# A change to a kernel

A Trainium2 kernel in raw Bass. Each change is traced through the code before it is run; then its result is given, and at the end why.

## The inputs

From the reference program:

~~~python
kernel_name = 'mk_metaformer_d1_conv_nhwc1024_r4_0f139f'
~~~

The reference program's inputs, by name, type and shape:

~~~text
x: float32 [8, 16, 16, 256]
L0_conv_Wq: float32 [256, 256]
L0_conv_bq: float32 [256]
L0_conv_Wk: float32 [256, 256]
L0_conv_bk: float32 [256]
L0_conv_Wv: float32 [256, 256]
L0_conv_bv: float32 [256]
L0_conv_Wo: float32 [256, 256]
L0_conv_bo: float32 [256]
L0_conv_sigma: float32 [1]
L0_ffn_wg: float32 [256, 8]
L0_ffn_w1: float32 [8, 256, 1024]
L0_ffn_w2: float32 [8, 1024, 256]
~~~

## The kernel

This version passes the check below. Parts that the changes do not touch are left out, as marked.

~~~python
import numpy as np
from contextlib import ExitStack
import concourse.bass as bass
from concourse import mybir
B, HH, WW, D = 8, 16, 16, 256
TB = HH * WW
N = B * TB
P = 128
DC = D // P
NT = N // P
E, F = 8, 1024
CAP = N // E
FC = F // P
EPS_C, EPS_T = 1e-6, 1e-5
COL_TOK, COL_GATE, COL_NMR, COL_RSTD = D, D + 1, D + 2, D + 3
RW = D + 4
# ... lines 17 to 22 stand in the diff
def shape_constants():
    p = np.arange(P)
    k = np.arange(P)
    kk = np.arange(TB)
    same_row = (p[:, None] // WW) == (k[None, :] // WW)
    dist_row = np.where(same_row, (p[:, None] % WW - k[None, :] % WW) ** 2, 0)
# ... lines 29 to 31 left out
    rank = np.tile(E - np.arange(E), (P, 2))
    off_row, off_col = np.where(same_row, 0, OFF), np.where(same_col, 0, OFF)
    table = np.concatenate([upper, dist_row, off_row, *dist_col, off_col, rank], 1).astype(np.float32)
# ... lines 35 to 38 left out
TABLE_W = 3 * P + 3 * TB + 2 * E
def wait_apart(eng, sem, value, passed):
    wait(eng, sem, value)
    eng.sem_inc(passed, 1)
def wait(eng, sem, value):
    if isinstance(value, int) and value <= 0:
        return
    eng.wait_ge(sem, value)
class Chain:
    def __init__(self, eng, sem):
        self.eng, self.sem, self.n = eng, sem, 0
# ... lines 50 to 52 left out
    def done(self, instruction=None):
        if instruction is not None:
            self.mark(instruction)
        self.eng.wait_ge(self.sem, self.n)
def build(nc, x, Wq, bq, Wk, bk, Wv, bv, Wo, bo, sigma, wg, w1, w2, tables_in, eye, tokens, slots, out):
    f32, f32r, bf16, i32, u32 = mybir.dt.float32, mybir.dt.float32r, mybir.dt.bfloat16, mybir.dt.int32, mybir.dt.uint32
    ALU, ACT, AX = mybir.AluOpType, mybir.ActivationFunctionType, mybir.AxisListType
    ctx = ExitStack()
    with ctx:
        def sb(name, shape, dt=f32):
            return ctx.enter_context(nc.sbuf_tensor(name, shape, dt))
        def bank(name):
            return ctx.enter_context(nc.psum_tensor(name, [P, 512], f32))
        def sem(name):
            return ctx.enter_context(nc.semaphore(name))
# ... lines 68 to 71 left out
        rank = table[:, 3 * P + 3 * TB:TABLE_W].rearrange("p (a b) -> p a b", a=2)
        ident_sb = sb("ident", [P, P])
        ident = ident_sb[:, :]
        token = sb("token", [P, NT], i32)
        ones = sb("ones", [P, P], bf16)
        w1_in_sb, w2_in_sb = sb("w1_in_sb", [P, DC, F]), sb("w2_in_sb", [P, FC, D])
# ... lines 78 to 81 left out
        bo_sb = sb("bo_sb", [P, D])
# ... lines 83 to 86 left out
        a_high, a_low = (sb(f"a_{n}", [P, DC, D], f32r) for n in ("high", "low"))
# ... lines 88 to 92 left out
        obias = sb("obias", [P, D])
        scrap = sb("scrap", [P, 1])
        minus_half = sb("minus_half", [P, NT])
        sl_sb = sb("sl", [P, NT * RW])
        sl = sl_sb[:, :].rearrange("p (t r) -> p t r", t=NT)
        x_sb = sl_sb[:, 0:NT * D].rearrange("p (t d) -> p t d", t=NT)
# ... lines 99 to 101 left out
        xn = sb("xn", [P, 2, D])
        xb = [sb(f"xb{j}", [P, 2, D]) for j in range(2)]
# ... lines 104 to 106 left out
        x_logit = sb("x_logit", [P, 2, E])
        pre_logit = [sb(f"pre_logit{j}", [P, 2, E]) for j in range(2)]
        s_row, s_col = sb("s_row", [P, 2, P]), sb("s_col", [P, 2, TB])
        ntop = sb("ntop", [P, 2, 2])
        e_row, e_col = sb("e_row", [P, 2, P]), sb("e_col", [P, 2, TB])
# ... lines 112 to 129 stand in the diff
        w1_high, w1_low = ([sb(f"w1_{n}{j}", [P, DC, F], f32r) for j in range(2)] for n in ("high", "low"))
        w2_high, w2_low = ([sb(f"w2_{n}{j}", [P, FC, D], f32r) for j in range(2)] for n in ("high", "low"))
        h_high, h_low = ([sb(f"h_{n}{j}", [P, FC, CAP], f32r) for j in range(2)] for n in ("high", "low"))
        y = [sb(f"y{j}", [P, 2, D]) for j in range(2)]
        goal = [sb(f"goal{j}", [P, 2], i32) for j in range(2)]
# ... lines 135 to 142 left out
        ps_wgsum, ps_qbias, ps_obias, ps_ow = bank_pT[:, 0:E], bank_pT[:, E:E + DC], ps_o[:, 1, 0:D], ps_o[:, 1, D:VW]
# ... lines 144 to 148 left out
        const_in, eye_in, weights_in, wv_in, small_in, wg_in, token_in = (sem(n) for n in (
            "const_in", "eye_in", "weights_in", "wv_in", "small_in", "wg_in", "token_in"))
        bq_in, rows_in = sem("bq_in"), sem("rows_in")
        x_in = [sem(f"x_in{j}") for j in range(len(X_GROUPS))]
        w1_in, w2_in = sem("w1_in"), sem("w2_in")
# ... lines 154 to 161 stand in the diff
        wide_ready = sem("wide_ready")
        setup_step = sem("setup_step")
        fold_a, fold_wo, fold_m = sem("fold_a"), sem("fold_wo"), sem("fold_m")
        qbias_made, wgsum_made, wo_wgc_made, obias_made = (sem(n) for n in ("qbias_made", "wgsum_made", "wo_wgc_made", "obias_made"))
        a_high_ready, a_ready, wo_ready, m_high_ready, m_ready, b_ready = (sem(n) for n in (
            "a_high_ready", "a_ready", "wo_ready", "m_high_ready", "m_ready", "b_ready"))
        wgc_ready, wo_wgc_ready, qbias_ready = sem("wgc_ready"), sem("wo_wgc_ready"), sem("qbias_ready")
        var_ready, rstd_ready, nmr_ready, std_ready = (sem(n) for n in ("var_ready", "rstd_ready", "nmr_ready", "std_ready"))
# ... lines 170 to 177 left out
        o_made, x2_ready = sem("o_made"), sem("x2_ready")
        o_first_made = sem("o_first_made")
        var2_ready, rstd2_ready = sem("var2_ready"), sem("rstd2_ready")
        shifted_ready, lexp_ready = sem("shifted_ready"), sem("lexp_ready")
        chosen_ready, count_made, count_read, slot_ready = (sem(n) for n in ("chosen_ready", "count_made", "count_read", "slot_ready"))
        token_ready = sem("token_ready")
        attn_step, norm_step, place_step = sem("attn_step"), sem("norm_step"), sem("place_step")
# ... lines 185 to 192 left out
        out_view = out_rows.rearrange("(t p) d -> p t d", p=P)
# ... lines 194 to 198 left out
        def pairs(eng, first, last, body):
            assert (last - first) % 2 == 1
            with eng.Fori(0, (last - first + 1) // 2) as turn:
                for step in range(2):
                    n = first + step
                    body(turn + n // 2, n % 2)
        def peeled(n, body, **how):
            body(n // 2, n % 2, **how)
# ... lines 207 to 221 stand in the diff
                a, b = X_GROUPS[g]
                sp.dma_start(x_sb[:, a:b, :], x_view[:, a:b, :]).then_inc(x_in[g], 16)
            sp.dma_start(wk_sb, matrix(Wk)).then_inc(weights_in, 16)
            load_x(0)
            load_x(1)
# ... lines 227 to 230 left out
                for columns, b in ((bv_sb, bv), (bo_cols, bo)):
                    sp.dma_start(columns[:, :], b.rearrange("(c p) -> p c", p=P)).then_inc(small_in, 16)
            sp.dma_start(table_in[:, :], tables_in).then_inc(const_in, 16)
            load_x(2)
            sp.dma_start(w1_in_sb[:, :, :], w1_view[0]).then_inc(w1_in, 16)
# ... lines 236 to 258 stand in the diff
                sp.dma_start(sl[:, bass.ds(4 * k + 2 * j, 2), :], slots_view[:, bass.ds(4 * k + 2 * j, 2), :]).then_inc(slots_in[j], 16)
            peeled(0, load_slots)
            peeled(1, load_slots)
            sp.wait_ge(w1_split, 2)
            sp.dma_start(w1_in_sb[:, :, :], w1_view[2]).then_inc(w1_in, 16)
            sp.wait_ge(w2_split, 1)
            sp.dma_start(w2_in_sb[:, :, :], w2_view[1]).then_inc(w2_in, 16)
            pairs(sp, 2, E - 1, load_slots)
            sp.sem_inc(y_free, 2)
            def load_weights(k, j, w1_too=True):
# ... lines 269 to 275 left out
                sp.sem_inc(y_free, 1)
            pairs(sp, 2, E - 3, load_weights)
# ... lines 278 to 282 left out
        def _(pool):
            nc.gpsimd.memset(empty[:, :], 0.0).then_inc(token_ready, 1)
            pool.wait_ge(token_ready, 1)
            nc.gpsimd.memset(empty[:, COL_TOK:COL_TOK + 1].bitcast(i32), NOWHERE).then_inc(empty_ready, 1)
            nc.gpsimd.dma_start(sigma_sb[:, :], sigma[None, :].to_broadcast([P, 1])).then_inc(rows_in, 16)
            nc.gpsimd.dma_start(bo_sb[:, :], bo[None, :].to_broadcast([P, D])).then_inc(rows_in, 16)
            def first_rstd(g):
                a, b = X_GROUPS[g]
# ... lines 291 to 293 left out
                nc.gpsimd.tensor_tensor(nmr[:, a:b], minus_mean[:, a:b], rstd[:, a:b], ALU.mult).then_inc(nmr_ready, 1)
                nc.gpsimd.tensor_tensor(std[:, a:b], var_eps[:, a:b], rstd[:, a:b], ALU.mult).then_inc(std_ready, 1)
# ... lines 296 to 301 left out
            nc.gpsimd.tensor_tensor(bo_wide[:, :, :], bo_cols_wide, ones_wide[:, :].unsqueeze(1).to_broadcast([P, DC, P]),
                                    ALU.mult).then_inc(wide_ready, 1)
# ... lines 304 to 306 left out
            nc.gpsimd.tensor_tensor(w1_low[0][:, :, :], w1_in_sb[:, :, :], w1_high[0][:, :, :].bitcast(f32), ALU.subtract).then_inc(w1_split, 1)
            first_rstd(4)
            pool.wait_ge(b_ready, 1)
            def rstd2(k, j):
                pool.wait_ge(var2_ready, 2 * k + j + 1)
                nc.gpsimd.tensor_tensor(row_of(k, j)[:, :, COL_RSTD], var_eps2[:, :], minus_half[:, 0:2], ALU.pow).then_inc(rstd2_ready, 1)
            def scatter_rows(k, j, tiles=range(2)):
                if 0 in tiles:
                    wait_apart(pool, slot_ready, 2 * k + j + 1, pool_passed)
                for t in tiles:
# ... lines 317 to 323 stand in the diff
                elif not second:
                    rstd2(k - 1, j)
                nc.gpsimd.tensor_tensor(xb[j][:, :, :], x_sb[:, bass.ds(4 * k + 2 * j, 2), :],
                                        obias[:, None, :].to_broadcast([P, 2, D]), ALU.add).then_inc(xb_ready, 1)
                if last:
                    rstd2(k - 1, j)
                if second and not first:
# ... lines 331 to 333 left out
                if not second:
                    scatter_rows(k - 1, j)
                elif not first:
                    pool.wait_ge(slots_empty, 16)
            def split_w2(n, j):
                for part in range(2):
                    pool.wait_ge(w2_high_ready, 2 * n + part + 1)
# ... lines 341 to 355 stand in the diff
                for c in range(2):
                    if last or c == 0:
                        wait_apart(pool, y_ready[j], k + 1 + c, pool_passed)
                    nc.gpsimd.indirect_dma_start(
                        out_rows, bass.IndirectOffsetOnAxis(ap=goal[j][:, c:c + 1].bitcast(u32), axis=0),
# ... lines 361 to 364 left out
            pairs(pool, 0, E - 3, expert)
            peeled(E - 2, expert)
            peeled(E - 1, scatter_y, last=True)
        @block.tensor
        def _(pe):
# ... lines 370 to 373 left out
            def three_passes(out_ap, stationary, moving, last="moving", before_last=None):
                n = len(stationary)
                for c in range(n):
                    (a_h, a_l), (b_h, b_l) = stationary[c], moving[c]
                    second = (a_h, b_l) if last == "stationary" else (a_l, b_h)
                    nc.tensor.matmul(out_ap, a_h, b_h, start=c == 0, stop=False)
                    nc.tensor.matmul(out_ap, *second, start=False, stop=False)
                if before_last:
                    before_last()
                for c in range(n):
                    (a_h, a_l), (b_h, b_l) = stationary[c], moving[c]
                    third = (a_l, b_h) if last == "stationary" else (a_h, b_l)
# ... lines 386 to 389 left out
            def transpose_x(k, j):
                i = 2 * k + j
                pe.wait_ge(xn_ready, i + 1)
                wait(pe, xT_ready, i)
                for t in range(2):
                    for c in range(DC):
                        step = nc.tensor.transpose(ps_xT[:, c, t * P:(t + 1) * P], xn[:, t, c * P:(c + 1) * P], ident)
                step.then_inc(xT_made, 1)
            def query(k, j):
                i = 2 * k + j
                pe.wait_ge(xT_high_ready, i + 1)
                wait(pe, q_ready, i)
                for d in range(DC):
                    step = three_passes(ps_q[:, d, :], [(a_high[:, c, chunk[d]], a_low[:, c, chunk[d]]) for c in range(DC)],
                                        [(xT_high[j][:, c, :], xT_low[j][:, c, :]) for c in range(DC)],
                                        before_last=(lambda: pe.wait_ge(xT_ready, i + 1)) if d == 0 else None)
                step.then_inc(q_made, 1)
            def scores(k, j):
# ... lines 408 to 410 left out
                for t in range(2):
                    step = three_passes(ps_s[:, t, :], [(qT_high[:, c, chunk[t]], qT_low[:, c, chunk[t]]) for c in range(DC)],
                                        [(xT_high[j][:, c, :], xT_low[j][:, c, :]) for c in range(DC)], last="stationary",
                                        before_last=(lambda: pe.wait_ge(q_ready, i + 1)) if t == 0 else None)
                step.then_inc(s_made, 1)
            def values(k, j):
                i = 2 * k + j
                wait(pe, x_logit_ready, i)
                for t in range(2):
                    step = three_passes(ps_v[:, t, 0:MW], [(xT_high[j][:, c, chunk[t]], xT_low[j][:, c, chunk[t]]) for c in range(DC)],
                                        [(m_high[:, c, :], m_low[:, c, :]) for c in range(DC)])
                step.then_inc(v_made, 1)
            def transpose_prob(k, j):
                i = 2 * k + j
                pe.wait_ge(prob_ready, i + 1)
                wait(pe, pT_ready, i)
                pe.wait_ge(count_read, i + 1)
                for t in range(2):
                    for c in range(2):
                        step = nc.tensor.transpose(ps_pT[:, c, t * P:(t + 1) * P], prob[:, t, c * P:(c + 1) * P], ident)
                step.then_inc(pT_made, 1)
            def attention_out(k, j, t):
                i = 2 * k + j
# ... lines 434 to 439 stand in the diff
                    step = nc.tensor.matmul(ps_o[:, t, 0:VW], pT[:, c, t * P:(t + 1) * P], v_sb[j][:, c, :], start=c == 0, stop=c == 1)
                if t == 1:
                    step.then_inc(o_made, 1)
                elif isinstance(k, int) and i == B - 1:
                    step.then_inc(o_first_made, 1)
            def counts(k, j):
                pe.wait_ge(chosen_ready, 2 * k + j + 1)
                nc.tensor.matmul(ps_count[:, 0, :], upper, chosen[:, 0, :], start=True, stop=False)
                nc.tensor.matmul(ps_count[:, 0, :], ones[:, :], before[j][:, :], start=False, stop=True)
                nc.tensor.matmul(ps_count[:, 1, :], upper, chosen[:, 1, :], start=True, stop=False)
# ... lines 450 to 474 stand in the diff
                step.then_inc(wo_wgc_made, 1)
            def fold_values():
                pe.wait_ge(wo_ready, 1)
                pe.wait_ge(wo_wgc_ready, 1)
                pe.wait_ge(wv_in, 16)
# ... lines 480 to 507 left out
            step.then_inc(fold_wo, 1)
            pe.wait_ge(bq_in, 16)
            pe.wait_ge(wgc_ready, 1)
            for d in range(DC):
                step = product(ps_qbias[:, d:d + 1], wk_sb, bq_sb[:, :].unsqueeze(2), chunk[d], whole)
            step.then_inc(qbias_made, 1)
# ... lines 514 to 522 stand in the diff
            peeled(B - 1, attention_out, t=1)
            peeled(B - 1, counts)
            def gather_T(k, j):
                e = 2 * k + j
                pe.wait_ge(xs_ready, e + 1)
                for t in range(2):
# ... lines 529 to 543 left out
            def expert_out(k, j, last=False):
# ... lines 545 to 547 left out
                for t in range(2):
                    own = slice(t * P, (t + 1) * P)
                    step = three_passes(ps_y_last[t] if last else ps_y[j][:, t, :],
                                        [(h_high[j][:, f, own], h_low[j][:, f, own]) for f in range(FC)],
                                        [(w2_high[j][:, f, :], w2_low[j][:, f, :]) for f in range(FC)])
                    if last or t == 1:
# ... lines 554 to 563 left out
            pairs(pe, 0, E - 3, expert)
            peeled(E - 2, expert, two_on=False)
            pe.wait_ge(y_ready[1], E // 2 - 1)
            peeled(E - 1, expert_out, last=True)
        @block.scalar
        def _(act):
# ... lines 570 to 572 left out
            def normalised_x(k, j):
                i = 2 * k + j
                wait(act, xT_made, i)
                for t in range(2):
                    r = 4 * k + 2 * j + t
                    step = nc.scalar.activation(xn[:, t, :], x_sb[:, bass.ds(r, 1), :], ACT.Identity,
                                                scale=rstd[:, bass.ds(r, 1)], bias=nmr[:, bass.ds(r, 1)])
                step.then_inc(xn_ready, 1)
            act.wait_ge(ones_ready, 1)
            nc.scalar.activation(scrap[:, :], ones_wide[:, 0:1], ACT.Exp)
            act.wait_ge(nmr_ready, 1)
            peeled(0, normalised_x)
# ... lines 585 to 587 left out
            def query(k, j):
                i = 2 * k + j
                act.wait_ge(q_made, i + 1)
                for d in range(DC):
                    step = nc.scalar.activation(qT_high[:, d, :], ps_q[:, d, :], ACT.Identity, bias=qbias[:, d:d + 1])
                step.then_inc(q_high_ready, 1)
            def transposed_prob(k, j):
                act.wait_ge(pT_made, 2 * k + j + 1)
                wait(act, o_made, 2 * k + j)
                nc.scalar.activation(pT[:, :, :], ps_pT, ACT.Copy).then_inc(pT_ready, 1)
            def exponentials(k, j):
                for t in range(2):
                    act.wait_ge(top_ready, 4 * (2 * k + j) + 2 * t + 2)
                    nc.scalar.activation(e_col[:, t, :], s_col[:, t, :], ACT.Exp, bias=ntop[:, t, 0:1], scale=-1.0, accum_out=esum[:, t:t + 1])
                    step = nc.scalar.activation(e_row[:, t, :], s_row[:, t, :], ACT.Exp, bias=ntop[:, t, 1:2], scale=-1.0, accum_out=esum[:, 2 + t:3 + t])
                step.then_inc(e_ready, 1)
            def values(k, j):
                act.wait_ge(v_made, 2 * k + j + 1)
                wait(act, pre_ready, 2 * k + j)
                nc.scalar.activation(v_sb[j][:, :, :], ps_v[:, :, 0:VW], ACT.Copy).then_inc(v_ready, 1)
                for t in range(2):
                    step = nc.scalar.activation(x_logit[:, t, :], ps_v[:, t, VW:MW], ACT.Copy, scale=std[:, bass.ds(4 * k + 2 * j + t, 1)])
                step.then_inc(x_logit_ready, 1)
            def gate_exp(k, j):
                i = 2 * k + j
# ... lines 613 to 640 stand in the diff
                for part in range(2):
                    half = slice(part * parts, (part + 1) * parts)
                    nc.scalar.activation(high[j][:, half, :], raw[:, half, :], ACT.Copy).then_inc(ready, 1)
            def split_w1(n, j):
                split_w(w1_high, w1_in, w1_in_sb, w1_high_ready, n, j)
# ... lines 646 to 648 left out
            nc.scalar.activation(a_high[:, :, :], ps_q, ACT.Copy, scale=-1.0).then_inc(a_high_ready, 1)
            peeled(0, transposed_x)
            act.wait_ge(fold_wo, 1)
            nc.scalar.activation(woT[:, :, 0:D], ps_s, ACT.Copy).then_inc(wo_ready, 1)
            act.wait_ge(nmr_ready, 2)
            peeled(1, normalised_x)
            act.wait_ge(qbias_ready, 1)
            peeled(0, query)
            def values_high():
                act.wait_ge(wgc_ready, 1)
                nc.scalar.activation(m_high[:, :, VW:MW], wgc[:, :, :], ACT.Copy)
# ... lines 660 to 666 stand in the diff
            act.dma_start(out_view[:, NT - 2:NT, :], row_last[:, :, 0:D]).then_inc(x2_stored_last, 16)
            peeled(B - 1, gate_exp)
            split_w2(0, 0)
            def gathered_T(k, j):
                act.wait_ge(gT_made, 2 * k + j + 1)
# ... lines 672 to 689 left out
            pairs(act, 0, E - 3, expert)
            peeled(E - 2, expert, two_on=False)
        @block.vector
        def _(dve):
            setup = Chain(dve, setup_step)
            nc.vector.memset(ones_wide[:, :], 1.0).then_inc(ones_ready, 1)
            dve.sem_inc(count_read, 2)
# ... lines 697 to 699 left out
            def first_norm(g):
                a, b = X_GROUPS[g]
# ... lines 702 to 708 left out
                nc.vector.tensor_scalar(minus_mean[:, a:b], mean_var[:, a:b, 0], -1.0, None, ALU.mult)
                nc.vector.tensor_scalar(var_eps[:, a:b], mean_var[:, a:b, 1], EPS_C, None, ALU.add).then_inc(var_ready, 1)
            def low_part(low, exact, high):
                return nc.vector.tensor_tensor(low, exact, high.bitcast(f32), ALU.subtract)
# ... lines 713 to 715 left out
            def query_low(k, j):
                dve.wait_ge(q_high_ready, 2 * k + j + 1)
                for d in range(DC):
                    step = nc.vector.scalar_tensor_tensor(qT_low[:, d, :], ps_q[:, d, :], qbias[:, d:d + 1],
                                                          qT_high[:, d, :].bitcast(f32), ALU.add, ALU.subtract)
                step.then_inc(q_ready, 1)
            def masks():
                dve.wait_ge(const_in, 16)
                dve.wait_ge(rows_in, 32)
                setup.mark(nc.vector.tensor_tensor(decay[:, 0:1], sigma_sb[:, :], sigma_sb[:, :], ALU.mult))
                setup.done()
                setup.done(nc.vector.reciprocal(decay[:, 1:2], decay[:, 0:1]))
                setup.done(nc.vector.tensor_scalar(decay[:, 0:1], decay[:, 1:2], 0.5, None, ALU.mult))
                setup.mark(nc.vector.scalar_tensor_tensor(mask_row[:, :], dist_row, decay[:, 0:1], off_row, ALU.mult, ALU.add))
                setup.mark(nc.vector.scalar_tensor_tensor(halves(mask_col[:, :]), halves(dist_col), decay[:, 0:1],
                                                          off_col.unsqueeze(1).to_broadcast([P, 2, TB]), ALU.mult, ALU.add))
# ... lines 732 to 734 left out
            setup.done(nc.vector.scalar_tensor_tensor(wgc[:, :, :], ps_wgsum.unsqueeze(1).to_broadcast([P, DC, E]), -1.0 / D,
                                                      wg_sb[:, :, :], ALU.mult, ALU.add))
            dve.sem_inc(wgc_ready, 1)
            dve.wait_ge(a_high_ready, 1)
            nc.vector.scalar_tensor_tensor(a_low[:, :, :], ps_q, -1.0, a_high[:, :, :].bitcast(f32), ALU.mult, ALU.subtract).then_inc(a_ready, 1)
            peeled(0, x_low)
            dve.wait_ge(qbias_made, 1)
            nc.vector.tensor_scalar(qbias[:, :], ps_qbias, -1.0, None, ALU.mult).then_inc(qbias_ready, 1)
            dve.wait_ge(wo_wgc_made, 1)
            nc.vector.tensor_copy(woT[:, :, D:VW], ps_wo_wgc).then_inc(wo_wgc_ready, 1)
            masks()
            first_norm(2)
            peeled(0, query_low)
            first_norm(3)
            def values_low():
                dve.wait_ge(m_high_ready, 1)
                low_part(m_low[:, :, VW:MW], wgc[:, :, :], m_high[:, :, VW:MW])
                low_part(m_low[:, :, 0:VW], ps_v[:, :, 0:VW], m_high[:, :, 0:VW]).then_inc(m_ready, 1)
            setup.done()
            def bias_rows():
                dve.wait_ge(obias_made, 1)
                setup.mark(nc.vector.tensor_copy(ow[:, :], ps_ow))
                nc.vector.tensor_tensor(obias[:, :], ps_obias, bo_sb[:, :], ALU.add).then_inc(b_ready, 1)
            def maxima(k, j):
                def column(t):
                    nc.vector.tensor_tensor_reduce(
                        out=s_col[:, t, :], in0=ps_s[:, t, :], in1=mask_col[:, t * TB:(t + 1) * TB], scale=1.0,
                        scalar=3e38, op0=ALU.add, op1=ALU.min, accum_out=ntop[:, t, 0:1]).then_inc(top_ready, 1)
                def own_row(t):
                    nc.vector.tensor_tensor_reduce(
                        out=s_row[:, t, :], in0=ps_s[:, t, t * P:(t + 1) * P], in1=mask_row[:, :], scale=1.0,
                        scalar=3e38, op0=ALU.add, op1=ALU.min, accum_out=ntop[:, t, 1:2]).then_inc(top_ready, 1)
                wait_apart(dve, s_made, 2 * k + j + 1, dve_passed)
                for t in range(2):
                    column(t)
                    own_row(t)
# ... lines 771 to 774 left out
            def probabilities(k, j):
# ... lines 776 to 778 left out
                for t in range(2):
                    nc.vector.tensor_scalar(prob[:, t, :], e_col[:, t, :], einv[:, t:t + 1], None, ALU.mult).then_inc(attn_step, 1)
                for t in range(2):
                    own = prob[:, t, t * P:(t + 1) * P]
                    dve.wait_ge(attn_step, 3 * i + 2 + t)
                    step = nc.vector.scalar_tensor_tensor(own, e_row[:, t, :], einv[:, 2 + t:3 + t], own, ALU.mult, ALU.add)
                step.then_inc(prob_ready, 1)
            def wide(a):
                return a.unsqueeze(2).to_broadcast([P, 2, E])
            def residual(k, j):
# ... lines 789 to 796 stand in the diff
            def shift_logits(k, j):
                i = 2 * k + j
                start = 9 * i
                dve.wait_ge(norm_step, start + 1)
                nc.vector.tensor_reduce(lmax[:, :], logit[:, :, :], axis=AX.X, op=ALU.max).then_inc(norm_step, 1)
# ... lines 802 to 808 stand in the diff
                nc.vector.bn_stats(stats2[:, 1, :], row_of(k, j)[:, 1, 0:D]).then_inc(norm_step, 1)
# ... lines 810 to 816 stand in the diff
                nc.vector.tensor_reduce(rmax[:, :], ranked[:, :, :], axis=AX.X, op=ALU.max).then_inc(norm_step, 1)
                dve.wait_ge(norm_step, start + 8)
                nc.vector.tensor_scalar(var_eps2[:, :], mean_var2[:, :, 1], EPS_T, None, ALU.add).then_inc(var2_ready, 1)
                dve.wait_ge(norm_step, start + 9)
                nc.vector.tensor_tensor(chosen[:, :, :], rank, wide(rmax[:, :]), ALU.is_equal).then_inc(chosen_ready, 1)
            def place(k, j):
# ... lines 823 to 825 left out
                nc.vector.tensor_tensor(counted[:, :, :], ps_count, chosen[:, :, :], ALU.mult).then_inc(count_read, 1)
# ... lines 827 to 830 left out
                nc.vector.scalar_tensor_tensor(row_of(k, j)[:, :, COL_NMR], mean_var2[:, :, 0], -1.0, row_of(k, j)[:, :, COL_RSTD],
                                               ALU.mult, ALU.mult).then_inc(place_step, 1)
                dve.wait_ge(place_step, start + 2)
                nc.vector.tensor_scalar(over[:, :], loc[:, :], float(CAP), float(NOWHERE), ALU.is_gt, ALU.mult).then_inc(place_step, 1)
                nc.vector.scalar_tensor_tensor(place_of[:, :], rmax[:, :], -float(CAP), loc[:, :], ALU.mult, ALU.add).then_inc(place_step, 1)
                nc.vector.tensor_tensor(before[1 - j][:, :], before[j][:, :], both[:, :], ALU.add).then_inc(place_step, 1)
            def finish_rows(k, j):
                i = 2 * k + j
                dve.wait_ge(lexp_ready, i + 1)
                nc.vector.reciprocal(row_of(k, j)[:, :, COL_GATE], gsum[:, :]).then_inc(place_step, 1)
# ... lines 841 to 864 stand in the diff
                if not second:
                    place(k - 1, j)
# ... lines 867 to 872 stand in the diff
                for t in range(2):
                    r = 4 * k + 2 * j + t
                    step = nc.vector.tensor_scalar(xs[j][:, t, :], sl[:, bass.ds(r, 1), 0:D], sl[:, bass.ds(r, 1), COL_RSTD:COL_RSTD + 1],
                                                   sl[:, bass.ds(r, 1), COL_NMR:COL_NMR + 1], ALU.mult, ALU.add)
                step.then_inc(xs_ready, 1)
            def output_rows(k, j, last=False):
                e = 2 * k + j
                dve.wait_ge(y_free, e + 1)
                nc.vector.tensor_copy(goal[j][:, :], sl[:, bass.ds(4 * k + 2 * j, 2), COL_TOK].bitcast(i32)).then_inc(goal_ready, 1)
                for t in range(2):
                    if last or t == 0:
                        dve.wait_ge(y_made, e + 1 + t)
                    r = 4 * k + 2 * j + t
                    step = nc.vector.scalar_tensor_tensor(y[j][:, t, :], ps_y_last[t] if last else ps_y[j][:, t, :], sl[:, bass.ds(r, 1), COL_GATE:COL_GATE + 1],
                                                          sl[:, bass.ds(r, 1), 0:D], ALU.mult, ALU.add)
                    if last or t == 1:
                        step.then_inc(y_ready[j], 1)
            def split_w1(n, j):
                for c in range(DC):
                    dve.wait_ge(w1_high_ready, DC * n + c + 1)
                    step = nc.vector.tensor_tensor(w1_low[j][:, c, :], w1_in_sb[:, c, :], w1_high[j][:, c, :].bitcast(f32), ALU.subtract)
                step.then_inc(w1_split, 1)
            def gathered_low(k, j):
                dve.wait_ge(gT_ready, 2 * k + j + 1)
                nc.vector.tensor_tensor(xg_low[j][:, :, :], ps_gT[j], xg_high[j][:, :, :].bitcast(f32), ALU.subtract).then_inc(xg_split, 1)
            def hidden_low(k, j):
                e = 2 * k + j
                for q in range(FC // 2):
                    dve.wait_ge(h_high_ready, (FC // 2) * e + q + 1)
                    nc.vector.scalar_tensor_tensor(h_low[j][:, 2 * q:2 * q + 2, :], ps_h[q], 0.0,
                                                   h_high[j][:, 2 * q:2 * q + 2, :].bitcast(f32), ALU.max, ALU.subtract).then_inc(h_split, 1)
            def expert(k, j, two_on=True):
                if two_on:
                    gathered(k + 1, j)
                hidden_low(*((k, 1) if j == 0 else (k + 1, 0)))
                if two_on:
# ... lines 909 to 918 stand in the diff
                nc.vector.bn_stats(stats2[:, 0, :], row_last[:, 0, 0:D]).then_inc(norm_step, 1)
            def last_choice():
                start = 9 * (B - 1)
                dve.wait_ge(o_made, B)
                nc.vector.tensor_tensor(row_last[:, 1, 0:D], ps_o[:, 1, 0:D], xb[1][:, 1, :], ALU.add).then_inc(x2_ready, 1)
                nc.vector.tensor_copy(row_last[:, :, COL_TOK].bitcast(i32), token[:, NT - 2:NT]).then_inc(norm_step, 1)
                dve.wait_ge(x2_ready, B)
                nc.vector.bn_stats(stats2[:, 1, :], row_last[:, 1, 0:D]).then_inc(norm_step, 1)
                dve.wait_ge(pre_ready, B)
                nc.vector.tensor_tensor(logit[:, :, :], ps_o[:, :, D:VW], pre_logit[1][:, :, :], ALU.add).then_inc(norm_step, 1)
                dve.wait_ge(norm_step, start + 4)
                for t in range(2):
                    nc.vector.bn_aggr(mean_var2[:, t, :], stats2[:, t, :]).then_inc(norm_step, 1)
                dve.wait_ge(norm_step, start + 5)
                nc.vector.tensor_reduce(lmax[:, :], logit[:, :, :], axis=AX.X, op=ALU.max).then_inc(norm_step, 1)
# ... lines 934 to 948 stand in the diff
            peeled(B - 2, finish_rows)
            last_choice()
            peeled(B - 1, place)
            peeled(B - 1, finish_rows)
            split_w1(1, 1)
# ... lines 954 to 958 left out
            pairs(dve, 0, E - 3, expert)
            peeled(E - 2, expert, two_on=False)
            peeled(E - 1, output_rows, last=True)
_INS = ["x", "L0_conv_Wq", "L0_conv_bq", "L0_conv_Wk", "L0_conv_bk", "L0_conv_Wv", "L0_conv_bv", "L0_conv_Wo",
        "L0_conv_bo", "L0_conv_sigma", "L0_ffn_wg", "L0_ffn_w1", "L0_ffn_w2"]
def kernel(**inputs):
# ... lines 965 to 973 left out
    slots = nc.dram_tensor("slots", [N, RW], mybir.dt.float32, kind="Internal").ap()
    out = nc.dram_tensor("out_0", [B, HH, WW, D], mybir.dt.float32, kind="ExternalOutput").ap()
# ... lines 976 to 978 left out
~~~

## The check

Each version is built for the chip and then run in the instruction-level simulator with its race detector on. The run must end, and the outputs must be finite and agree with the reference within bounds. A version can fail by a data race, a semaphore race, a deadlock, NaN or inf, wrong values, a read of memory that it has not written, or a refusal by the build. The simulator fills memory that was never written with NaN and refuses most reads of bytes that still belong to an earlier tile.

## Change 1, to the kernel above

~~~diff
--- before.py
+++ after.py
@@ -17,6 +17,7 @@
 VW = D + E
 MW = D + 2 * E
 NOWHERE = 2 * N
+ROWS = 3
 X_GROUPS = ((0, 2), (2, 4), (4, 6), (6, 8), (8, 12), (12, NT))
 WARM_UP, WARM_LAST, WARM_BETWEEN = 10, 4, 36
 OFF = 1e30
@@ -112,18 +113,20 @@
         esum, einv = sb("esum", [P, 4]), sb("einv", [P, 4])
         prob = sb("prob", [P, 2, TB])
         pT = sb("pT", [P, 2, TB])
-        row = [sb(f"row{j}", [P, 2, RW]) for j in range(2)]
-        row_last, slot_last = sb("row_last", [P, 2, RW]), sb("slot_last", [P, 2], i32)
+        row = [sb(f"row{j}", [P, 2, RW]) for j in range(ROWS)]
+        row_last = row[(B - 1) % ROWS]
         stats2, mean_var2 = sb("stats2", [P, 2, 6]), sb("mean_var2", [P, 2, 2])
         var_eps2 = sb("var_eps2", [P, 2])
-        logit, lmax, shifted, lexp = sb("logit", [P, 2, E]), sb("lmax", [P, 2]), sb("shifted", [P, 2, E]), sb("lexp", [P, 2, E])
+        logit, lmax, lexp = sb("logit", [P, 2, E]), sb("lmax", [P, 2]), sb("lexp", [P, 2, E])
+        shifted = [sb(f"shifted{j}", [P, 2, E]) for j in range(2)]
         ranked, rmax = sb("ranked", [P, 2, E]), sb("rmax", [P, 2])
         chosen = sb("chosen", [P, 2, E], bf16)
         both = sb("both", [P, E], bf16)
         before = [sb(f"before{j}", [P, E], bf16) for j in range(2)]
         gsum = sb("gsum", [P, 2])
         counted, loc, over, place_of = sb("counted", [P, 2, E]), sb("loc", [P, 2]), sb("over", [P, 2]), sb("place_of", [P, 2])
-        slot = [sb(f"slot{j}", [P, 2], i32) for j in range(2)]
+        slot = [sb(f"slot{j}", [P, 2], i32) for j in range(ROWS)]
+        slot_last = slot[(B - 1) % ROWS]
         empty = sb("empty", [P, RW])
         xs = [sb(f"xs{j}", [P, 2, D]) for j in range(2)]
         xg_high, xg_low = ([sb(f"xg_{n}{j}", [P, DC, CAP], f32r) for j in range(2)] for n in ("high", "low"))
@@ -154,8 +157,8 @@
         w1_high_ready, w1_split, w2_high_ready, w2_split = (sem(n) for n in ("w1_high_ready", "w1_split", "w2_high_ready", "w2_split"))
         row_free, y_free = sem("row_free"), sem("y_free")
         slots_in = [sem(f"slots_in{j}") for j in range(2)]
-        x2_stored, x2_stored_last = [sem(f"x2_stored{j}") for j in range(2)], sem("x2_stored_last")
-        row_sent, row_sent_last = [sem(f"row_sent{j}") for j in range(2)], sem("row_sent_last")
+        x2_stored, x2_stored_last = [sem(f"x2_stored{j}") for j in range(ROWS)], sem("x2_stored_last")
+        row_sent, row_sent_last = [sem(f"row_sent{j}") for j in range(ROWS)], sem("row_sent_last")
         y_sent = [sem(f"y_sent{j}") for j in range(2)]
         slots_empty, empty_ready = sem("slots_empty"), sem("empty_ready")
         ones_ready = sem("ones_ready")
@@ -207,15 +210,12 @@
         def after(k, j):
             return (k, 1) if j == 0 else (k + 1, 0)
         def row_of(k, j):
-            return row_last if isinstance(k, int) and 2 * k + j == B - 1 else row[j]
+            return row[(2 * k + j) % ROWS]
         def slot_of(k, j):
-            return slot_last if row_of(k, j) is row_last else slot[j]
-        def sweep(eng, body):
-            peeled(0, body, first=True, second=True)
-            peeled(1, body, second=True)
-            pairs(eng, 2, B - 3, body)
-            peeled(B - 2, body, last_but_one=True)
-            peeled(B - 1, body, last_but_one=True, last=True)
+            return slot[(2 * k + j) % ROWS]
+        def sweep(body):
+            for i in range(B):
+                peeled(i, body, first=i == 0, second=i < 2, last_but_one=i >= B - 2, last=i == B - 1)
         @block.sync
         def _(sp):
             def load_x(g):
@@ -236,23 +236,26 @@
             for g in range(3, len(X_GROUPS)):
                 load_x(g)
             sp.dma_start(token[:, :], tokens).then_inc(token_in, 16)
-            sp.sem_inc(row_free, 4)
+            sp.sem_inc(row_free, 2 * ROWS)
             sp.wait_ge(xT_made, 1)
             sp.wait_ge(empty_ready, 1)
             sp.dma_start(slots_view, empty[:, None, :].to_broadcast([P, NT, RW])).then_inc(slots_empty, 16)
             sp.wait_ge(m_ready, 1)
             sp.dma_start(w2_in_sb[:, :, :], w2_view[0]).then_inc(w2_in, 16)
             def store_x2(k, j):
-                sp.wait_ge(x2_ready, 2 * k + j + 1)
-                sp.dma_start(out_view[:, bass.ds(4 * k + 2 * j, 2), :], row[j][:, :, 0:D]).then_inc(x2_stored[j], 16)
-                sp.wait_ge(x2_stored[j], 16 * (k + 1))
+                i = 2 * k + j
+                n, turn = i % ROWS, i // ROWS
+                sp.wait_ge(x2_ready, i + 1)
+                sp.dma_start(out_view[:, 2 * i:2 * i + 2, :], row[n][:, :, 0:D]).then_inc(x2_stored[n], 16)
+                sp.wait_ge(x2_stored[n], 16 * (turn + 1))
                 sp.sem_inc(row_free, 1)
-                sp.wait_ge(row_sent[j], 32 * (k + 1))
+                sp.wait_ge(row_sent[n], 32 * (turn + 1))
                 sp.sem_inc(row_free, 1)
             peeled(0, store_x2)
             sp.wait_ge(w1_split, 1)
             sp.dma_start(w1_in_sb[:, :, :], w1_view[1]).then_inc(w1_in, 16)
-            pairs(sp, 1, B - 2, store_x2)
+            for i in range(1, B - 1):
+                peeled(i, store_x2)
             sp.wait_ge(row_sent_last, 32)
             def load_slots(k, j):
                 wait(sp, slots_in[j], 16 * k)
@@ -317,7 +320,7 @@
                     nc.gpsimd.indirect_dma_start(
                         slots, bass.IndirectOffsetOnAxis(ap=slot_of(k, j)[:, t:t + 1].bitcast(u32), axis=0),
                         row_of(k, j)[:, t, :], None, bounds_check=N - 1, oob_is_err=False).then_inc(
-                            row_sent_last if row_of(k, j) is row_last else row_sent[j], 16)
+                            row_sent_last if 2 * k + j == B - 1 else row_sent[(2 * k + j) % ROWS], 16)
             def batch(k, j, first=False, second=False, last_but_one=False, last=False):
                 if last:
                     pool.wait_ge(x2_ready, B - 2)
@@ -341,15 +344,15 @@
                     half = slice(part * FC // 2, (part + 1) * FC // 2)
                     step = nc.gpsimd.tensor_tensor(w2_low[j][:, half, :], w2_in_sb[:, half, :], w2_high[j][:, half, :].bitcast(f32), ALU.subtract)
                 step.then_inc(w2_split, 1)
-            sweep(pool, batch)
+            sweep(batch)
             peeled(B - 2, rstd2)
             peeled(B - 2, scatter_rows, tiles=[0])
             peeled(B - 1, rstd2)
             peeled(B - 2, scatter_rows, tiles=[1])
             peeled(B - 1, scatter_rows)
             split_w2(0, 0)
-            for j in range(2):
-                pool.wait_ge(x2_stored[j], 16 * (B // 2 - j))
+            for n in range(ROWS):
+                pool.wait_ge(x2_stored[n], 16 * len(range(n, B - 1, ROWS)))
             pool.wait_ge(x2_stored_last, 16)
             def scatter_y(k, j, last=False):
                 pool.wait_ge(goal_ready, 2 * k + j + 1)
@@ -434,6 +437,8 @@
                 if t == 0:
                     pe.wait_ge(pT_ready, i + 1)
                     pe.wait_ge(v_ready, i + 1)
+                    if i == 0:
+                        pe.wait_ge(b_ready, 1)
                     wait(pe, x2_ready, i)
                     wait(pe, norm_step, 9 * (i - 1) + 1)
                 for c in range(2):
@@ -450,25 +455,25 @@
                 nc.tensor.matmul(ps_count[:, 1, :], ones[:, :], chosen[:, 0, :], start=False, stop=False)
                 nc.tensor.matmul(ps_count[:, 1, :], ones[:, :], before[j][:, :], start=False, stop=True).then_inc(count_made, 1)
             def batch(k, j, first=False, second=False, last_but_one=False, last=False):
-                if not last:
-                    transpose_x(*after(k, j))
+                previous = (k, 0) if j == 1 else (k - 1, 1)
                 scores(k, j)
-                previous = (k, 0) if j == 1 else (k - 1, 1)
-                if not first:
-                    transpose_prob(*previous)
                 if first:
                     fold_biases()
-                    query(*after(k, j))
-                    pe.wait_ge(m_ready, 1)
-                values(k, j)
-                if not last and not first:
-                    query(*after(k, j))
                 if not first:
                     attention_out(*previous, 0)
                 if not second:
                     counts(k - 1, j)
                 if not first:
                     attention_out(*previous, 1)
+                if first:
+                    query(*after(k, j))
+                    pe.wait_ge(m_ready, 1)
+                values(k, j)
+                if not first and not last:
+                    query(*after(k, j))
+                transpose_prob(k, j)
+                if not last_but_one:
+                    transpose_x(k + 1, j)
             def fold_logits():
                 for d in range(DC):
                     step = product(ps_wo_wgc[:, d, :], wo_sb, wgc, chunk[d], whole)
@@ -514,9 +519,9 @@
             fold_logits()
             pe.wait_ge(a_ready, 1)
             peeled(0, query)
+            peeled(1, transpose_x)
             fold_values()
-            sweep(pe, batch)
-            peeled(B - 1, transpose_prob)
+            sweep(batch)
             keep_warm(WARM_LAST)
             peeled(B - 1, attention_out, t=0)
             peeled(B - 2, counts)
@@ -613,28 +618,27 @@
                 act.wait_ge(shifted_ready, i + 1)
                 act.wait_ge(rstd2_ready, i + 1)
                 for t in range(2):
-                    step = nc.scalar.activation(lexp[:, t, :], shifted[:, t, :], ACT.Exp, scale=row_of(k, j)[:, t, COL_RSTD:COL_RSTD + 1],
+                    step = nc.scalar.activation(lexp[:, t, :], shifted[j][:, t, :], ACT.Exp, scale=row_of(k, j)[:, t, COL_RSTD:COL_RSTD + 1],
                                                 accum_out=gsum[:, t:t + 1])
                 step.then_inc(lexp_ready, 1)
             def batch(k, j, first=False, second=False, last_but_one=False, last=False):
+                if not first:
+                    transposed_prob(*((k, 0) if j == 1 else (k - 1, 1)))
                 if not last:
                     transposed_x(*after(k, j))
-                if not last_but_one and not first:
-                    act.wait_ge(nmr_ready, 4 if second else len(X_GROUPS))
-                    normalised_x(k + 1, j)
                 if first:
                     values_high()
-                else:
-                    transposed_prob(*((k, 0) if j == 1 else (k - 1, 1)))
+                if not last_but_one:
+                    act.wait_ge(nmr_ready, 3 if first else 4 if second else len(X_GROUPS))
+                    normalised_x(k + 1, j)
                 exponentials(k, j)
-                if not last:
-                    query(*after(k, j))
-                if first:
-                    act.wait_ge(nmr_ready, 3)
-                    normalised_x(k + 1, j)
-                values(k, j)
                 if not second:
                     gate_exp(k - 1, j)
+                if first:
+                    query(*after(k, j))
+                values(k, j)
+                if not first and not last:
+                    query(*after(k, j))
             def split_w(high, loaded, raw, ready, n, j):
                 act.wait_ge(loaded, 16 * (n + 1))
                 parts = raw.shape[1] // 2
@@ -660,7 +664,7 @@
                 act.wait_ge(fold_m, 1)
                 nc.scalar.activation(m_high[:, :, 0:VW], ps_v[:, :, 0:VW], ACT.Copy).then_inc(m_high_ready, 1)
             split_w1(0, 0)
-            sweep(act, batch)
+            sweep(batch)
             peeled(B - 1, transposed_prob)
             peeled(B - 2, gate_exp)
             act.wait_ge(x2_ready, B)
@@ -789,8 +793,7 @@
                 i = 2 * k + j
                 dve.wait_ge(o_made, i + 1)
                 dve.wait_ge(xb_ready, i + 1)
-                if row_of(k, j) is not row_last:
-                    dve.wait_ge(row_free, 2 * i + 2)
+                dve.wait_ge(row_free, 2 * i + 2)
                 nc.vector.tensor_tensor(row_of(k, j)[:, :, 0:D], ps_o[:, :, 0:D], xb[j][:, :, :], ALU.add).then_inc(x2_ready, 1)
                 dve.wait_ge(pre_ready, i + 1)
                 nc.vector.tensor_tensor(logit[:, :, :], ps_o[:, :, D:VW], pre_logit[j][:, :, :], ALU.add).then_inc(norm_step, 1)
@@ -802,7 +805,7 @@
                 dve.wait_ge(x2_ready, i + 1)
                 nc.vector.bn_stats(stats2[:, 0, :], row_of(k, j)[:, 0, 0:D]).then_inc(norm_step, 1)
                 dve.wait_ge(norm_step, start + 2)
-                nc.vector.tensor_tensor(shifted[:, :, :], logit[:, :, :], wide(lmax[:, :]), ALU.subtract).then_inc(shifted_ready, 1)
+                nc.vector.tensor_tensor(shifted[j][:, :, :], logit[:, :, :], wide(lmax[:, :]), ALU.subtract).then_inc(shifted_ready, 1)
             def choose(k, j):
                 i = 2 * k + j
                 start = 9 * i
@@ -810,7 +813,7 @@
                 nc.vector.tensor_copy(row_of(k, j)[:, :, COL_TOK].bitcast(i32), token[:, bass.ds(4 * k + 2 * j, 2)]).then_inc(norm_step, 1)
                 dve.wait_ge(norm_step, start + 4)
                 dve.wait_ge(shifted_ready, i + 1)
-                nc.vector.scalar_tensor_tensor(ranked[:, :, :], shifted[:, :, :], 0.0, rank, ALU.is_equal, ALU.mult).then_inc(norm_step, 1)
+                nc.vector.scalar_tensor_tensor(ranked[:, :, :], shifted[j][:, :, :], 0.0, rank, ALU.is_equal, ALU.mult).then_inc(norm_step, 1)
                 for t in range(2):
                     nc.vector.bn_aggr(mean_var2[:, t, :], stats2[:, t, :]).then_inc(norm_step, 1)
                 dve.wait_ge(norm_step, start + 6)
@@ -841,24 +844,23 @@
                 dve.wait_ge(place_step, 7 * i + 6)
                 nc.vector.scalar_tensor_tensor(slot_of(k, j)[:, :], place_of[:, :], float(CAP * E - 1), over[:, :], ALU.add, ALU.add).then_inc(slot_ready, 1)
             def batch(k, j, first=False, second=False, last_but_one=False, last=False):
+                previous = (k, 0) if j == 1 else (k - 1, 1)
+                if not second:
+                    choose(k - 1, j)
                 if not last:
                     x_low(*after(k, j))
-                maxima(k, j)
-                if not second:
-                    residual(k - 1, j)
                 if first:
                     values_low()
+                maxima(k, j)
+                if not first:
+                    residual(*previous)
+                    shift_logits(*previous)
                 if first:
                     first_norm(4)
                     query_low(*after(k, j))
                 elif second:
                     first_norm(5)
-                else:
-                    shift_logits(k - 1, j)
-                    choose(k - 1, j)
                 sums(k, j)
-                if not first and not last:
-                    query_low(*after(k, j))
                 probabilities(k, j)
                 if first:
                     bias_rows()
@@ -867,6 +869,8 @@
                     finish_rows(k - 1, j)
                 elif not first:
                     dve.wait_ge(token_in, 16)
+                if not first and not last:
+                    query_low(*after(k, j))
             def gathered(k, j):
                 e = 2 * k + j
                 dve.wait_ge(slots_in[j], 16 * (k + 1))
@@ -909,10 +913,11 @@
                     gathered_low(k + 1, j)
                     split_w1(2 * k + j + 2, j)
                 output_rows(k, j)
-            sweep(dve, batch)
+            sweep(batch)
             def last_first_tile():
                 dve.wait_ge(o_first_made, 1)
                 dve.wait_ge(xb_ready, B)
+                dve.wait_ge(row_free, 2 * B)
                 nc.vector.tensor_tensor(row_last[:, 0, 0:D], ps_o[:, 0, 0:D], xb[1][:, 0, :], ALU.add).then_inc(norm_step, 1)
             def last_first_stats():
                 dve.wait_ge(norm_step, 9 * (B - 1) + 1)
@@ -934,15 +939,14 @@
                 dve.wait_ge(norm_step, start + 7)
                 nc.vector.tensor_scalar(var_eps2[:, :], mean_var2[:, :, 1], EPS_T, None, ALU.add).then_inc(var2_ready, 1)
                 dve.wait_ge(norm_step, start + 8)
-                nc.vector.tensor_tensor(shifted[:, :, :], logit[:, :, :], wide(lmax[:, :]), ALU.subtract).then_inc(shifted_ready, 1)
+                nc.vector.tensor_tensor(shifted[1][:, :, :], logit[:, :, :], wide(lmax[:, :]), ALU.subtract).then_inc(shifted_ready, 1)
                 dve.wait_ge(shifted_ready, B)
-                nc.vector.scalar_tensor_tensor(ranked[:, :, :], shifted[:, :, :], 0.0, rank, ALU.is_equal, ALU.mult).then_inc(norm_step, 1)
+                nc.vector.scalar_tensor_tensor(ranked[:, :, :], shifted[1][:, :, :], 0.0, rank, ALU.is_equal, ALU.mult).then_inc(norm_step, 1)
                 dve.wait_ge(norm_step, start + 9)
                 nc.vector.tensor_reduce(rmax[:, :], ranked[:, :, :], axis=AX.X, op=ALU.max).then_inc(norm_step, 1)
                 dve.wait_ge(norm_step, start + 10)
                 nc.vector.tensor_tensor(chosen[:, :, :], rank, wide(rmax[:, :]), ALU.is_equal).then_inc(chosen_ready, 1)
-            for part in (residual, shift_logits, choose):
-                peeled(B - 2, part)
+            peeled(B - 2, choose)
             last_first_tile()
             peeled(B - 2, place)
             last_first_stats()
~~~

### Trace

1. Hunks in order.
- `ROWS = 3` is added.
- `row` and `slot` become rings of three. `row_last` and `slot_last` alias ring entry 7 % 3 = 1. `shifted` gets two buffers.
- `x2_stored` and `row_sent` become three semaphores each.
- `row_of` and `slot_of` use modulo. `sweep(body)` unrolls eight batches.
- SP: `row_free` starts at 6, and `store_x2` indexes by `n, turn`.
- Pool: the `row_sent` choice and the `x2_stored` waits change.
- PE: `b_ready` guards the first `attention_out`, the batch is reordered, and `transpose_x(1)` moves ahead of `fold_values`.
- ACT and DVE: batches are reordered, `shifted[j]` is used, and `last_first_tile` waits `row_free` 2*B.

2. Names and space. `sweep` loses its engine argument, and the pool, pe, act and dve calls all drop it. Every `k` reaching `row_of` is a Python int, so list indexing is legal. Per partition, one 2080-byte row and one 8-byte slot replace `row_last` and `slot_last`. The net growth is 64 bytes for `shifted`. Shapes and dtypes are unchanged. The total cannot be formed from the printed lines.

3. Ring of rows. Can residual(i) overwrite a row still being sent? `row_free` is 6 + 2(m+1) after `store_x2(m)`, and residual(i) waits 2i+2.
- i = 0, 1, 2 need 2, 4, 6: met at the start.
- i = 3 needs 8, so both increments of store 0 must be in. The second follows `row_sent[0]` ≥ 32, meaning both scatters have landed.
- i = 6 needs 14, reached by store 3.
- The last row (entry 1, last used by batch 4) needs 16 = 6 + 10, reached by store 4, and `last_first_tile` waits exactly that.

`slot` entries follow the same chain, since `finish_rows(i)` comes after residual(i) on DVE.

4. Ring semaphore counts. Entry 0 carries batches 0, 3, 6: `x2_stored[0]` 48, `row_sent[0]` 96. Entries 1 and 2 carry 1, 4 and 2, 5: 32 and 64. Pool waits `16 * len(range(n, B - 1, ROWS))` = 48, 32, 32. Each new DMA on one semaphore follows a wait on the full count, as the Trainium skill's DMA page asks, so no partial counts mix. Batch 7 uses the `_last` semaphores. Counts agree.

5. Does the ring deadlock? residual(3) runs in DVE batch 4 and needs scatter(0), which Pool issues in its batch 2 after `slot_ready` 1 from DVE batch 2. In general residual(i) is in batch i+1 and its needed scatter in batch i-1. No cycle.

6. PE, batch 0: scores(0), fold_biases, query(1), values(0), transpose_prob(0), transpose_x(2). query(1) needs x_low(1), which opens DVE batch 0 and needs ACT `transposed_x(1)`. That waits `xT_made` 2, supplied by the moved `peeled(1, transpose_x)`. `values_high` comes next and waits `fold_m`, issued later on PE without needing ACT. normalised_x(2) waits `nmr_ready` 3, fed by `first_norm(2)` in setup. transpose_prob(0) needs `count_read` 1, and the seed is 2. Everything advances.

7. PE, batch 4: scores(4); attention_out(3,0) needs `pT_ready` 4, the first item of ACT batch 4, which waits `pT_made` 4 from the end of PE batch 3. counts(2) needs `chosen_ready` 3 from choose(2), first in DVE batch 4. values(4) needs `x_logit_ready` 4. query(5) needs x_low(5). transpose_prob(4) needs `prob_ready` 5 and `count_read` 5 (seed 2 plus place 0, 1, 2). DVE reaches place(2) after probabilities(4). transpose_x(6) needs normalised_x(6), earlier in ACT batch 4. residual(3) needs attention_out(3,1), ahead of values(4). No ring of waits forms. The producer of `pre_ready` is left out, so its exact place is not assumed.

8. PE, batch 7: no query and no transpose_x. transpose_prob(7) waits `count_read` 8 = 2 + six places, place(5) being in DVE batch 7. The tail then runs attention_out(7,0), counts(6), attention_out(7,1), counts(7). residual(6) and shift_logits(6) already ran in DVE batch 7, so `x2_ready` 7 and `norm_step` 55 are available.

9. `norm_step` numbering. residual adds 1, shift_logits 2 (`lmax`, first stats), choose 6 (second stats, token, ranked, two aggregates, rmax): nine per batch. choose(i-2) opens batch i and residual(i-1) follows, so the series stays in batch order and `9 * i` remains the base.

10. `shifted` and `gsum`. shift_logits(i-1) now runs before finish_rows(i-2). Does it destroy data still being read? `shifted[j]` was last used by i-3, whose gate_exp was awaited through `lexp_ready` in finish_rows(i-3). choose(i-2) reads the other buffer. gate_exp(i-1) overwrites `gsum` only after `rstd2_ready` i, hence after `var2_ready` from choose(i-1) in DVE batch i+1. That comes after the reciprocal of finish_rows(i-2). `logit`, `lmax`, `stats2` and `var_eps2` are rewritten only after choose or place waited for their readers.

11. Bias banks. `ps_obias` and `ps_ow` live in `ps_o[:, 1]`. attention_out(0) now precedes query(2), so it loses the indirect order through x_low(2). The added `pe.wait_ge(b_ready, 1)` restores it: `b_ready` rides on the obias add, behind the `ow` copy in the strict FIFO VectorE queue. PE then has no reader left in that bank.

12. `ps_pT` and `ps_count`. If they share a bank, counts(i-2) follows attention_out(i-1,0), which saw `pT_ready` i, so ACT has read. transpose_prob(i) follows `count_read` i+1. The single `prob` is rewritten in probabilities(i) after residual(i-1) saw `o_made` i, hence after transpose_prob(i-1).

13. `xT_high[j]`, `v_sb[j]`, `xb[j]`. transposed_x(i+1) waits `xT_made` i+2, and PE issued that transpose after values(i-1), the last reader; TensorE matmuls complete in program order. values(i) on ACT follows `o_made` i-1, covering attention_out(i-2). xb(i) on Pool follows rstd2(i-2), or `x2_ready` 6 in the last batch.

14. The moved `transpose_x(1)` precedes the `wo_wgc_ready` wait. It would collide only if `ps_wo_wgc` sat in the transpose bank, and that placement is left out, as is `keep_warm`'s target. No printed line shows a conflict.

15. Weighing. The riskiest new access is attention_out(0) into the bias banks, closed by the `b_ready` wait. Next are the row rewrites, closed by `row_free, 2 * i + 2`. No fault is found in the printed lines. The remaining doubt is the hidden bank map. The forecast is a pass.

Verdict before the run: it passes the check (chance of passing: 82 in 100).

### Result

The version passed the check. It also gave the right result on a Trainium2 chip.

## Why change 1 passed

A near version failed with a data race:

~~~text
PsumBankConflict: PSUM bank conflict (core 0): PE WRITE(banks_o) and the earlier DVE READ(banks_o) both use PSUM bank 7, partitions 0-31, and nothing orders them: the earlier instruction is DVE instruction #70 and engine PE is only synchronized with DVE instructions through #68.
Prior Instruction I-2032 : DVE TensorTensor out=[dt.float32@obias_set:[[256, 128], [1, 256]]] in=[dt.float32@banks_o_set+512:[[1024, 128], [1, 256]], dt.float32@bo_sb_set:[[256, 128], [1, 256]]] op=AluOpType.add  update:S[b_ready]++1
[cut]
~~~

From that version to this one:

~~~diff
--- before.py
+++ after.py
@@ -438,4 +438,6 @@
                     pe.wait_ge(pT_ready, i + 1)
                     pe.wait_ge(v_ready, i + 1)
+                    if i == 0:
+                        pe.wait_ge(b_ready, 1)
                     wait(pe, x2_ready, i)
                     wait(pe, norm_step, 9 * (i - 1) + 1)
~~~

The easiest place to break is the reordered PE `batch`. `ps_obias` and `ps_ow` lie in `ps_o[:, 1]`, and DVE reads both in `bias_rows`.

In the old order, batch 1 ran `query(*after(k, j))` before `attention_out(*previous, 0)`. That query needs the DVE work of `x_low(2)`, which is queued after `bias_rows`. The new order puts `attention_out` of item 0 ahead of that query.

For item 0 the other waits do not cover the read. `pT_ready` reaches back only to `probabilities(0)`, which DVE issues before `bias_rows`. `v_ready` comes from ACT. `wait(pe, x2_ready, i)` and `wait(pe, norm_step, 9 * (i - 1) + 1)` get 0 and -8 and return without waiting.

`if i == 0: pe.wait_ge(b_ready, 1)` closes the gap, because `b_ready` is raised by the obias add itself. Without those two lines, the message names that add, DVE #70, reading `banks_o` in bank 7, against a PE write. PE is synchronized only through #68, likely the last op of `probabilities(0)`. The ordering rule comes from the message; the PSUM skill page also makes such a same-bank overlap an error. The near version on a chip: not run.

The three-deep row ring holds through `dve.wait_ge(row_free, 2 * i + 2)` and, for the last row, `dve.wait_ge(row_free, 2 * B)`.

The trace in hindsight. The forecast was right. Step 11 decided it: it named the lost order through `x_low(2)` and the wait that replaces it, and the near run confirms that pair. The ring counts of steps 3 and 4 recount correctly: 6 at the start, 16 after `store_x2(4)`, and Pool waits of 48, 32 and 32.

Step 4 is too broad in saying that each new DMA on one semaphore follows a wait on the full count: `scatter_rows` issues the two scatters of a batch on one `row_sent` semaphore with no wait between them. That is harmless, because SP waits for the full 32 of the pair, and the next pair on that semaphore comes only after that wait.

Step 6 is false in "without needing ACT": `fold_values` has `pe.wait_ge(wo_ready, 1)`, raised by ACT, and the moved `transpose_x(1)` waits `xn_ready` 2, also from ACT. Both ACT instructions stand before `values_high`, so no cycle forms.

Steps 7, 10, 12 and 14 rested partly on left-out lines: the producer of `pre_ready`, the start of `place`, and the bank map. The pass settles these doubts for the simulator, including the moved transpose.

To carry over. When PE work is moved ahead of a query that had ordered it indirectly, check whether its PSUM bank still has a setup reader on another engine, and whether the first-trip waits are no-ops, so that nothing orders the write until an explicit wait that covers that read is added.
